# A change to a kernel

A Trainium2 kernel in raw Bass. Each change is traced through the code before it is run; then its result is given, and at the end why.

## The inputs

The reference program's inputs, by name, type and shape:

~~~text
L0_attn_x: float32 [16, 1024, 256]
L0_attn_W_ret: float32 [256, 256]
L0_attn_b_ret: float32 [256]
L0_attn_ln1_scale: float32 [256]
L0_attn_ln1_bias: float32 [256]
L0_attn_W1: float32 [256, 1024]
L0_attn_b1: float32 [1024]
L0_attn_W2: float32 [1024, 256]
L0_attn_b2: float32 [256]
L0_attn_ln2_scale: float32 [256]
L0_attn_ln2_bias: float32 [256]
L0_ffn_W_fc: float32 [1024, 256]
L0_ffn_ln_w: float32 [1024]
L0_ffn_ln_b: float32 [1024]
L0_ffn_W_proj: float32 [256, 1024]
~~~

## The kernel

This version passes the check below. Parts that the changes do not touch are left out, as marked.

~~~python
from contextlib import ExitStack
import concourse.bass as bass
from concourse import mybir
F32 = mybir.dt.float32
F16 = mybir.dt.float16
U32 = mybir.dt.uint32
ALU = mybir.AluOpType
ACT = mybir.ActivationFunctionType
AX_X = mybir.AxisListType.X
P = 128
H = 256
F = 1024
KC = H // P
FC = F // P
TILES = 4
TOK = TILES * P
HALF = 512
NG = 4
LAG = 2
# ... lines 20 to 23 left out
NORM_SCALE = 2.0 ** 10
PART_SCALE = 2.0 ** 14
GATE_SCALE = 2.0 ** 6
EPS = 1e-5
class Step:
    def __init__(self, pair, offset):
        self.pair, self.offset = pair, offset
    def shift(self, n):
        return Step(self.pair, self.offset + n)
    @property
    def parity(self):
        return self.offset % 2
    def value(self, per, n):
        return self.pair * (2 * per) + (self.offset * per + n)
def preln_retention_ffn_ternary_kernel(nc, x, W_ret, b_ret, ln1_scale, ln1_bias, W1, b1, W2, b2,
# ... lines 39 to 44 left out
    with ExitStack() as ctx:
        def sb(name, shape, dt=F32):
            return ctx.enter_context(nc.sbuf_tensor(name, shape, dt))
        def sem(name):
            return ctx.enter_context(nc.semaphore(name))
        wret_hi, wret_lo = sb("wret_hi", [P, KC, H], F16), sb("wret_lo", [P, KC, H], F16)
        w1_hi, w1_lo = sb("w1_hi", [P, KC, F], F16), sb("w1_lo", [P, KC, F], F16)
        w2_hi, w2_lo = sb("w2_hi", [P, FC, H], F16), sb("w2_lo", [P, FC, H], F16)
        qfc = sb("qfc", [P, KC, F], F16)
        qproj = sb("qproj", [P, FC, H], F16)
        wret_raw, w1_raw = sb("wret_raw", [P, KC, H]), sb("w1_raw", [P, KC, F])
        wfc_raw, wproj_raw = sb("wfc_raw", [P, FC, H]), sb("wproj_raw", [P, KC, F])
        bret_col, s1_col, bias1_col = sb("bret_col", [P, KC]), sb("s1_col", [P, KC]), sb("bias1_col", [P, KC])
        b1_col, lnw_col, lnb_col = sb("b1_col", [P, FC]), sb("lnw_col", [P, FC]), sb("lnb_col", [P, FC])
        s1_row, hbias_row, b2_row = sb("s1_row", [P, H]), sb("hbias_row", [P, H]), sb("b2_row", [P, H])
        s2_row, bias2_row = sb("s2_row", [P, H]), sb("bias2_row", [P, H])
        cs_row, bp_row = sb("cs_row", [P, H]), sb("bp_row", [P, H])
        gate_col = sb("gate_col", [P, FC])
        ident, ones = sb("ident", [P, P]), sb("ones", [P, P])
        halves = sb("halves", [P, TOK])
        expo = sb("expo", [P, TILES])
        abs_sum = sb("abs_sum", [P, 2])
        thr, nthr = sb("thr", [P, 2]), sb("nthr", [P, 2])
        peak, peak_all = sb("peak", [P, 5]), sb("peak_all", [P, 5])
        pow2, ipow2 = sb("pow2", [P, 5]), sb("ipow2", [P, 5])
        part_inv = sb("part_inv", [P, 5])
        w1_peak, w1_inv = sb("w1_peak", [P, KC]), sb("w1_inv", [P, KC])
        ret_scale, w1_scale, w2_scale, gate_back = (sb(n, [P, 1]) for n in
                                                    ("ret_scale", "w1_scale", "w2_scale", "gate_back"))
        x_in, x_bias = sb("x_in", [P, 2, TILES, H]), sb("x_bias", [P, 2, TILES, H])
        x0, hs, xhat = sb("x0", [P, TILES, H]), sb("hs", [P, TILES, H]), sb("xhat", [P, TILES, H])
# ... lines 76 to 90 left out
        scratch = [g2[:, 4 * n:4 * n + 4].rearrange("p c n -> p (c n)") for n in range(2)]
        qproj_f = over(y, "p s t n -> p (s t) n")
        w2_raw = over(x1, "p s t n -> p (s t) n")
        lhs_bc = [buffer[:].bitcast(F32).rearrange("p c (e n) -> p (c e) n", n=P)[:, 0:FC] for buffer in (g2T_hi, g2T_lo)]
        LN = ("x", "h", "z", "1")
# ... lines 96 to 99 left out
        rstd = {n: sb(f"rstd_{n}", [P, TILES]) for n in LN + ("g",)}
        g_back = sb("g_back", [P, TILES])
        neg_mean_g, mean_sq, mean2 = (sb(n, [P, TILES]) for n in ("neg_mean_g", "mean_sq", "mean2"))
# ... lines 103 to 109 stand in the diff
        bn_done = {n: sem(f"bn_done_{n}") for n in LN}
        mv_done = {n: sem(f"mv_done_{n}") for n in LN}
        st_ready = {n: sem(f"st_ready_{n}") for n in LN + ("g",)}
        rs_done = {n: sem(f"rs_done_{n}") for n in LN + ("g",)}
        x0_ready, xbias_ready = sem("x0_ready"), sem("xbias_ready")
        x0_transposed, x0_hi, x0_lo = sem("x0_transposed"), sem("x0_hi"), sem("x0_lo")
        gates_ready, tanh_ready, scan_ready = sem("gates_ready"), sem("tanh_ready"), sem("scan_ready")
        ret_back, hs_ready = sem("ret_back"), sem("hs_ready")
        xhat_ready, hmul_done, hres_ready = sem("xhat_ready"), sem("hmul_done"), sem("hres_ready")
        xh_transposed, xh_hi, xh_lo = sem("xh_transposed"), sem("xh_hi"), sem("xh_lo")
        up1, gelu1, g1_hi, g1_lo = sem("up1"), sem("gelu1"), sem("g1_hi"), sem("g1_lo")
        down1, z_ready = sem("down1"), sem("z_ready")
        zn_done, zmul_done, x1_ready = sem("zn_done"), sem("zmul_done"), sem("x1_ready")
        x2_ready, x1b_ready, gback_ready = sem("x2_ready"), sem("x1b_ready"), sem("gback_ready")
        x2_transposed, x2_hi, x2_lo = sem("x2_transposed"), sem("x2_hi"), sem("x2_lo")
        up2, gelu2 = sem("up2"), sem("gelu2")
        g2_hi, g2_lo, squared = sem("g2_hi"), sem("g2_lo"), sem("squared")
        g_added, sq_added = sem("g_added"), sem("sq_added")
# ... lines 128 to 137 stand in the diff
                step(Step(pair, first), middle=True)
                step(Step(pair, first + 1), middle=True)
            for k in range(last, BLOCKS + 2):
                step(Step(0, k))
        def wait_alone(engine, past, past_value, semaphore, value):
            if not isinstance(value, int):
# ... lines 144 to 149 stand in the diff
            engine.wait_ge(done, b.value(FC, c + 1))
            if c > 1:
                engine.wait_ge(added, b.value(FC - 1, c - 1))
            engine.tensor_tensor(g_sum[:, n], src[:, 0] if c == 1 else g_sum[:, n], src[:, c % slots], ALU.add)\
                .then_inc(added, 1)
        def half_pairs(b):
            return b.pair + b.offset // 2
        @block.sync
        def _(sp):
            def load(k):
# ... lines 160 to 170 stand in the diff
                    load(k.shift(3))
                if runs(k, middle, -2):
                    b = k.shift(-2)
                    sp.wait_ge(y_ready, b.value(1, 1))
                    sp.dma_start(out_flat[bass.ts(b.value(1, 0), TOK), :].rearrange("(t p) d -> p t d", p=P),
                                 y[:, b.parity]).then_inc(y_stored[b.parity], 16)
# ... lines 177 to 183 left out
            for s in y_stored:
                sp.wait_ge(s, 16 * BLOCKS // 2)
        @block.gpsimd
        def _(pool):
            pool.memset(ident[:], 0.0).then_inc(pool_setup, 1)
            pool.memset(ones[:], 1.0).then_inc(pool_setup, 1)
            pool.memset(halves[:], 0.5).then_inc(pool_setup, 1)
            pool.memset(expo[:], -0.5).then_inc(pool_setup, 1)
# ... lines 192 to 201 stand in the diff
                wait_alone(pool, pool_setup, 6, rs_done[n], b.value(1, 1))
            def normalise(dst, src, n, done):
                for t in range(TILES):
                    last = pool.tensor_scalar(dst[:, t], src[:, t], neg_mean[n][:, t:t + 1],
                                              rstd[n][:, t:t + 1], ALU.add, ALU.mult)
                last.then_inc(done, 1)
            def over_tiles(row):
                return row[:, None, :].to_broadcast([P, TILES, H])
            def step(k, middle=False):
                if runs(k, middle, -2):
                    b = k.shift(-2)
                    inverse_root("g", b)
                    pool.tensor_scalar(g_back[:], rstd["g"][:], gate_back[:, 0:1], None, ALU.mult)\
                        .then_inc(gback_ready, 1)
                if runs(k, middle, -1):
                    b = k.shift(-1)
                    inverse_root("1", b)
                    normalise(x2, x1[:, b.parity], "1", x2_ready)
                    pool.wait_ge(x2_ready, b.value(1, 1))
                    if not middle and b.offset == 0:
                        pool.wait_ge(dve_setup, SETUP_END)
                    pool.tensor_tensor(x1[:, b.parity], x1[:, b.parity], over_tiles(bp_row), ALU.add)\
# ... lines 224 to 245 stand in the diff
                if runs(k, middle, 0):
                    inverse_root("z", k)
                    normalise(x1[:, k.parity], z, "z", zn_done)
                    pool.wait_ge(zn_done, k.value(1, 1))
                    pool.tensor_tensor(x1[:, k.parity], x1[:, k.parity], over_tiles(s2_row), ALU.mult)\
                        .then_inc(zmul_done, 1)
# ... lines 252 to 280 stand in the diff
                    act.activation(dst[:, m], front[m][:], ACT.Copy).then_inc(done, 1)
            def gelu_second(b, c):
                act.wait_ge(up2, b.value(FC, c + 1))
                act.activation(g2[:, c], ring[c % NG][:], ACT.Gelu, scale=1.0 / NORM_SCALE).then_inc(gelu2, 1)
            def gelu_and_high(k, c):
                g = ring[c % NG]
                act.wait_ge(up1, k.value(FC, c + 1))
                act.activation(g[:], g[:], ACT.Gelu_apprx_tanh, bias=b1_col[:, c:c + 1],
                               scale=w1_scale[:, 0:1]).then_inc(gelu1, 1)
# ... lines 290 to 298 stand in the diff
                        for m in range(KC):
# ... lines 300 to 305 stand in the diff
                    gelu_second(k.shift(-1), 0)
                for c in range(FC):
                    if runs(k, middle, -1):
                        b = k.shift(-1)
                        if c + 1 < FC:
                            gelu_second(b, c + 1)
                        act.wait_ge(gelu2, b.value(FC, c + 1))
                        act.activation(g2T_hi[:, c], g2[:, c], ACT.Copy, scale=gate_col[:, c:c + 1])\
                            .then_inc(g2_hi, 1)
                        if c >= SQ:
                            act.wait_ge(sq_added, b.value(FC - 1, max(c - SQ, 1)))
# ... lines 317 to 323 stand in the diff
            def link(instruction):
                count[0] += 1
                instruction.then_inc(dve_setup, 1)
                dve.wait_ge(dve_setup, count[0])
# ... lines 328 to 406 stand in the diff
                dve.wait_ge(mv_done[n], b.value(1, 1))
# ... lines 408 to 413 stand in the diff
                    dve.tensor_tensor(dst_lo[:, m], front[m][:], dst_hi[:, m], ALU.subtract).then_inc(lo_done, 1)
            def finish(b, middle):
                dve.wait_ge(g_totals, b.value(2, 1))
                dve.tensor_scalar(neg_mean_g[:], front[0][:, 0:TILES], -1.0 / F, None, ALU.mult).then_inc(g_means, 1)
                dve.wait_ge(g_means, b.value(3, 1))
                if middle or b.offset >= 2:
                    dve.wait_ge(y_stored[b.parity], half_pairs(b) * 16)
                dve.wait_ge(down2, b.value(1, 1))
                for t in range(TILES):
                    last = dve.scalar_tensor_tensor(y[:, b.parity, t], cs_row[:], neg_mean_g[:, t:t + 1],
                                                    acc[t // 2][:, t % 2], ALU.mult, ALU.add)
                last.then_inc(centred, 1)
# ... lines 426 to 434 left out
            def finish_out(b):
# ... lines 436 to 438 left out
                for t in range(TILES):
                    last = dve.scalar_tensor_tensor(y[:, b.parity, t], y[:, b.parity, t], g_back[:, t:t + 1],
                                                    x1[:, b.parity, t], ALU.mult, ALU.add)
                last.then_inc(y_ready, 1)
            def step(k, middle=False):
# ... lines 444 to 446 left out
                for c in range(FC):
# ... lines 448 to 455 left out
                    if c == GATES_AT and runs(k, middle, 1):
                        b = k.shift(1)
                        for m in range(KC):
                            dve.wait_ge(tanh_ready, b.value(KC, m + 1))
                            first = b.parity == 0
# ... lines 461 to 467 left out
                    if c == RET_AT and runs(k, middle, 1):
                        b = k.shift(1)
                        for j in range(2):
                            dve.wait_ge(ret_back, b.value(2, j + 1))
                            dve.scalar_tensor_tensor(hs[:, 2 * j:2 * j + 2].rearrange("p t d -> p (t d)"),
                                                     front[j][:], NORM_SCALE / 4,
                                                     x0[:, 2 * j:2 * j + 2].rearrange("p t d -> p (t d)"),
                                                     ALU.mult, ALU.add).then_inc(hs_ready, 1)
                        dve.wait_ge(hs_ready, b.value(2, 2))
                        statistics("h", b, hs, NORM_SCALE ** -2, EPS)
# ... lines 478 to 486 stand in the diff
                    for j in range(2):
                        dve.scalar_tensor_tensor(z[:, 2 * j:2 * j + 2], acc[j][:], w2_scale[:, 0:1],
                                                 h_res[:, k.parity, 2 * j:2 * j + 2], ALU.mult, ALU.add)\
                            .then_inc(z_ready, 1)
                for c in range(FC):
                    if runs(k, middle, -1):
# ... lines 493 to 496 left out
                        dve.scalar_tensor_tensor(g2T_lo[:, c], g2[:, c], gate_col[:, c:c + 1],
                                                 g2T_hi[:, c], ALU.mult, ALU.subtract).then_inc(g2_lo, 1)
                    if c == XHAT_AT and runs(k, middle, 1):
                        low_parts(k.shift(1), xhT_hi, xhT_lo, xh_hi, xh_lo)
# ... lines 501 to 509 stand in the diff
                for m in range(KC):
                    if totals_of:
                        pe.wait_ge(g_means, totals_of.value(3, m + 1))
# ... lines 513 to 545 stand in the diff
                        last = pe.matmul(acc[n][:, 0], lhs_bc[n][:, c], qproj_f[:, c],
                                         start=(c == 0), stop=(c == FC - 1))
                last.then_inc(pe_setup, 1)
                pe.wait_ge(dve_setup, SETUP_END)
            def products(dst, parts, first=True, last=True, **kw):
                for n, (lhsT, rhs) in enumerate(parts):
                    mm = pe.matmul(dst, lhsT, rhs, start=first and n == 0, stop=last and n == len(parts) - 1, **kw)
                return mm
            def up_first(k, c):
                cols = slice(c * P, (c + 1) * P)
                products(ring[c % NG][:], [
                    p for kc in range(KC) for p in ((w1_hi[:, kc, cols], xhT_hi[:, kc]),
                                                    (w1_hi[:, kc, cols], xhT_lo[:, kc]),
                                                    (w1_lo[:, kc, cols], xhT_hi[:, kc]))]).then_inc(up1, 1)
            def down_first(k, c):
                pe.wait_ge(g1_lo, k.value(FC, c + 1))
                for t in range(TILES):
                    cols = slice(t * P, (t + 1) * P)
                    mm = products(acc[t // 2][:, t % 2], ((g1T_hi[:, c, cols], w2_hi[:, c]),
                                                          (g1T_hi[:, c, cols], w2_lo[:, c]),
                                                          (g1T_lo[:, c, cols], w2_hi[:, c])),
                                  first=c == 0 and t % 2 == 0, last=c == FC - 1, skip_group_check=True)
# ... lines 568 to 575 left out
            def totals(b, n):
                pe.wait_ge((g_added, sq_added)[n], b.value(FC - 1, FC - 1))
                for t in range(TILES):
                    last = pe.matmul(front[n][:, t:t + 1], g_sum[:, n, t * P:(t + 1) * P],
                                     ones[:, 0:1], start=t == 0, stop=True, skip_group_check=True)
                last.then_inc(g_totals, 1)
            def down_second(b, c):
                pe.wait_ge(g2_lo, b.value(FC, c + 1))
                for t in range(TILES):
                    cols = slice(t * P, (t + 1) * P)
                    mm = products(acc[t // 2][:, t % 2], ((g2T_hi[:, c, cols], qproj[:, c]),
                                                          (g2T_lo[:, c, cols], qproj[:, c])),
                                  first=c == 0 and t % 2 == 0, last=c == FC - 1, skip_group_check=True)
                if c == FC - 1:
                    mm.then_inc(down2, 1)
            def starts_early(k, middle):
                return middle or k.offset > 1
# ... lines 593 to 606 stand in the diff
                    if c == X0T_AT and runs(k, middle, 1):
# ... lines 608 to 613 stand in the diff
                            products(front[m][:], [
                                p for kc in range(KC) for p in ((wret_hi[:, kc, cols], x0T_hi[:, kc]),
# ... lines 616 to 621 stand in the diff
                        for t in range(TILES):
                            for m in range(KC):
                                mm = pe.transpose(front[t // 2][:, (t % 2) * H + m * P:(t % 2) * H + (m + 1) * P],
# ... lines 625 to 635 stand in the diff
                            pe.wait_ge(x2_lo, k.shift(-1).value(KC, KC))
                        up_second(k.shift(-1), ahead)
                for c in range(EARLY, FC + LAG2):
                    if runs(k, middle, -1):
                        if c < FC:
                            up_second(k.shift(-1), c)
                        if c >= LAG2:
# ... lines 643 to 645 left out
                            if 0 <= ahead < EARLY1 and runs(k, middle, 1) and starts_early(k.shift(1), middle):
                                if ahead == 0:
                                    pe.wait_ge(xh_lo, k.shift(1).value(KC, KC))
# ... lines 649 to 667 stand in the diff
_INS = ["L0_attn_x", "L0_attn_W_ret", "L0_attn_b_ret", "L0_attn_ln1_scale", "L0_attn_ln1_bias", "L0_attn_W1",
        "L0_attn_b1", "L0_attn_W2", "L0_attn_b2", "L0_attn_ln2_scale", "L0_attn_ln2_bias", "L0_ffn_W_fc",
# ... lines 670 to 689 left out
~~~

## The check

Each version is built for the chip and then run in the instruction-level simulator with its race detector on. The run must end, and the outputs must be finite and agree with the reference within bounds. A version can fail by a data race, a semaphore race, a deadlock, NaN or inf, wrong values, a read of memory that it has not written, or a refusal by the build. The simulator fills memory that was never written with NaN and refuses most reads of bytes that still belong to an earlier tile. The race detector takes semaphore waits and drains, with what follows from them, as order. Queue order serves between TensorE's matmuls and transposes, except in the row-tile case below; on another engine it does not order a compute instruction's write after an earlier compute instruction's read, whatever the distance. It also counts as data races, when nothing orders them, two engines on one PSUM bank and 32-partition quadrant, reads included; two matmuls from different row tiles of one tiling mode into one bank and quadrant; and two Pool instructions in which different Q7 cores both read or both write the same 16 partitions, the cores being counted from each operand's start partition. A wait on an engine's compute instruction covers its earlier compute instructions. Most reads of SBUF or PSUM bytes last written under another tensor's name are refused, padding included.

## Change 1, to the kernel above

~~~diff
--- before.py
+++ after.py
@@ -103,7 +103,7 @@
         acc = [ctx.enter_context(nc.psum_tensor(f"acc{j}", [P, 2, H], F32)) for j in range(2)]
         ring = [ctx.enter_context(nc.psum_tensor(f"ring{j}", [P, HALF], F32)) for j in range(NG)]
         front = [ctx.enter_context(nc.psum_tensor(f"front{j}", [P, HALF], F32)) for j in range(2)]
-        w_loaded, q_loaded, v_loaded = sem("w_loaded"), sem("q_loaded"), sem("v_loaded")
+        loaded = {n: sem(f"loaded_{n}") for n in ("W_ret", "W1", "W2", "W_fc_proj", "b_ret", "b1", "ln", "rows")}
         pool_setup, dve_setup, act_setup, pe_setup = (sem(n) for n in
                                                       ("pool_setup", "dve_setup", "act_setup", "pe_setup"))
         x_loaded, y_stored = [sem("x_loaded0"), sem("x_loaded1")], [sem("y_stored0"), sem("y_stored1")]
@@ -128,10 +128,8 @@
         g_totals, g_means, g_diff = sem("g_totals"), sem("g_means"), sem("g_diff")
         down2, centred, y_ready = sem("down2"), sem("centred"), sem("y_ready")
         block = ctx.enter_context(nc.Block())
-        def steps(engine, step, first, between=None):
-            for k in range(-2, first):
-                if k == 1 and between:
-                    between()
+        def steps(engine, step, start, first):
+            for k in range(start, first):
                 step(Step(0, k))
             last = BLOCKS - 2
             with engine.Fori(0, (last - first) // 2) as pair:
@@ -144,6 +142,8 @@
                 engine.compute_val(value)
             engine.wait_ge(past, past_value)
             engine.wait_ge(semaphore, value)
+        def at(k, middle, n):
+            return not middle and k.offset == n
         def runs(k, middle, shift):
             return middle or 0 <= k.offset + shift < BLOCKS
         def add_chunk(engine, b, n, c, src, slots, done, added):
@@ -160,11 +160,11 @@
                 sp.dma_start(x_in[:, k.parity], x_flat[bass.ts(k.value(1, 0), TOK), :]
                              .rearrange("(t p) d -> p t d", p=P)).then_inc(x_loaded[k.parity], 16)
             load(Step(0, 0))
-            for dst, src in ((w1_raw, W1), (w2_raw, W2), (wret_raw, W_ret)):
-                sp.dma_start(dst[:], src.rearrange("(c p) d -> p c d", p=P)).then_inc(w_loaded, 16)
+            for dst, src, name in ((wret_raw, W_ret, "W_ret"), (w1_raw, W1, "W1"), (w2_raw, W2, "W2")):
+                sp.dma_start(dst[:], src.rearrange("(c p) d -> p c d", p=P)).then_inc(loaded[name], 16)
             load(Step(0, 1))
             for dst, src in ((wfc_raw, W_fc), (wproj_raw, W_proj)):
-                sp.dma_start(dst[:], src.rearrange("(c p) d -> p c d", p=P)).then_inc(q_loaded, 16)
+                sp.dma_start(dst[:], src.rearrange("(c p) d -> p c d", p=P)).then_inc(loaded["W_fc_proj"], 16)
             def step(k, middle=False):
                 if runs(k, middle, 3) and runs(k, middle, 1):
                     sp.wait_ge(xbias_ready, k.shift(1).value(1, 1))
@@ -192,10 +192,10 @@
             pool.wait_ge(pool_setup, 4)
             pool.affine_select(out=ident[:], in_=ident[:], compare_op=ALU.not_equal, fill=1.0,
                                base=0, pattern=[[-1, P]], channel_multiplier=1).then_inc(pool_setup, 1)
-            pool.wait_ge(dve_setup, PEAKS)
-            pool.partition_all_reduce(peak_all[:], peak[:], P, bass.bass_isa.ReduceOp.max)\
-                .then_inc(pool_setup, 1)
-            pool.wait_ge(dve_setup, SCALES)
+            def over_partitions(n0, n1, count):
+                pool.wait_ge(dve_setup, count)
+                pool.partition_all_reduce(peak_all[:, n0:n1], peak[:, n0:n1], P, bass.bass_isa.ReduceOp.max)\
+                    .then_inc(pool_setup, 1)
             def inverse_root(n, b):
                 pool.wait_ge(st_ready[n], b.value(1, 1))
                 pool.tensor_tensor(rstd[n][:], var_eps[n][:], expo[:], ALU.pow).then_inc(rs_done[n], 1)
@@ -224,22 +224,28 @@
                         .then_inc(x1b_ready, 1)
                 if runs(k, middle, 1):
                     b = k.shift(1)
-                    if not middle and b.offset == 0:
+                    if at(k, middle, -1):
                         pool.wait_ge(x_loaded[0], 16)
+                        pool.wait_ge(loaded["rows"], 16 * 5)
                     pool.tensor_tensor(x_bias[:, b.parity], x_in[:, b.parity], over_tiles(bias2_row), ALU.add)\
                         .then_inc(xbias_ready, 1)
                     inverse_root("h", b)
                     normalise(xhat, hs, "h", xhat_ready)
+                if runs(k, middle, 2):
+                    b = k.shift(2)
+                    inverse_root("x", b)
+                    normalise(x0, x_in[:, b.parity], "x", x0_ready)
+                if at(k, middle, -1):
+                    over_partitions(4, 5, B1_PEAK)
+                    pool.wait_ge(dve_setup, ROWS)
+                if runs(k, middle, 1):
+                    b = k.shift(1)
                     pool.wait_ge(xhat_ready, b.value(1, 1))
                     pool.tensor_tensor(h_res[:, b.parity], xhat[:], over_tiles(s1_row), ALU.mult)\
                         .then_inc(hmul_done, 1)
                     pool.wait_ge(hmul_done, b.value(1, 1))
                     pool.tensor_tensor(h_res[:, b.parity], h_res[:, b.parity], over_tiles(hbias_row), ALU.add)\
                         .then_inc(hres_ready, 1)
-                if runs(k, middle, 2):
-                    b = k.shift(2)
-                    inverse_root("x", b)
-                    normalise(x0, x_in[:, b.parity], "x", x0_ready)
                 if runs(k, middle, -1):
                     for c in range(1, FC):
                         add_chunk(pool, k.shift(-1), 1, c, square, SQ, squared, sq_added)
@@ -252,29 +258,42 @@
                     pool.wait_ge(zmul_done, k.value(1, 1))
                     pool.tensor_tensor(x1[:, k.parity], x1[:, k.parity], x_bias[:, k.parity], ALU.add)\
                         .then_inc(x1_ready, 1)
-            steps(pool, step, 2)
+            over_partitions(0, 1, 1)
+            step(Step(0, -2))
+            over_partitions(1, 4, W_PEAKS)
+            steps(pool, step, -1, 2)
         @block.scalar
         def _(act):
-            cols = ((s1_col, ln1_scale), (bias1_col, ln1_bias), (b1_col, b1), (lnw_col, ln_w), (lnb_col, ln_b),
-                    (bret_col, b_ret))
+            cols = ((bret_col, b_ret, "b_ret"), (s1_col, ln1_scale, "b1"), (bias1_col, ln1_bias, "b1"),
+                    (b1_col, b1, "b1"), (lnw_col, ln_w, "ln"), (lnb_col, ln_b, "ln"))
             rows = ((s1_row, ln1_scale), (hbias_row, ln1_bias), (b2_row, b2), (s2_row, ln2_scale),
                     (bias2_row, ln2_bias))
-            for dst, src in cols:
+            for dst, src, name in cols:
                 with nc.allow_non_contiguous_dma("a few hundred elements, once"):
-                    act.dma_start(dst[:], src.rearrange("(c p) -> p c", p=P)).then_inc(v_loaded, 16)
+                    act.dma_start(dst[:], src.rearrange("(c p) -> p c", p=P)).then_inc(loaded[name], 16)
             for dst, src in rows:
-                act.dma_start(dst[:], src.partition_broadcast(P)).then_inc(v_loaded, 16)
-            act.wait_ge(w_loaded, 16 * 3)
-            act.wait_ge(dve_setup, SCALES)
+                act.dma_start(dst[:], src.partition_broadcast(P)).then_inc(loaded["rows"], 16)
+            act.wait_ge(loaded["W_ret"], 16)
+            act.wait_ge(dve_setup, RET_SCALES)
             act.activation(wret_hi[:], wret_raw[:], ACT.Copy, scale=part_inv[:, 0:1]).then_inc(act_setup, 1)
-            for kc in range(KC):
-                act.activation(w1_hi[:, kc], w1_raw[:, kc], ACT.Copy, scale=w1_inv[:, kc:kc + 1])\
-                    .then_inc(act_setup, 1)
-            act.activation(w2_hi[:], w2_raw, ACT.Copy, scale=part_inv[:, 2:3]).then_inc(act_setup, 1)
-            act.wait_ge(q_loaded, 16 * 2)
-            for n, raw in enumerate((wfc_raw, wproj_raw)):
-                act.activation(scratch[n], raw[:].rearrange("p c d -> p (c d)"), ACT.Abs,
-                               accum_out=abs_sum[:, n:n + 1]).then_inc(act_setup, 1)
+            def weights_high():
+                act.wait_ge(dve_setup, W_SCALES)
+                act.wait_ge(loaded["W1"], 16)
+                for kc in range(KC):
+                    act.activation(w1_hi[:, kc], w1_raw[:, kc], ACT.Copy, scale=w1_inv[:, kc:kc + 1])\
+                        .then_inc(act_setup, 1)
+                act.wait_ge(loaded["W2"], 16)
+                act.activation(w2_hi[:], w2_raw, ACT.Copy, scale=part_inv[:, 2:3]).then_inc(act_setup, 1)
+                act.wait_ge(loaded["W_fc_proj"], 16 * 2)
+                for n, raw in enumerate((wfc_raw, wproj_raw)):
+                    act.activation(scratch[n], raw[:].rearrange("p c d -> p (c d)"), ACT.Abs,
+                                   accum_out=abs_sum[:, n:n + 1]).then_inc(act_setup, 1)
+            def ternary_back(first, last):
+                for n in range(first, last):
+                    act.wait_ge(pe_setup, PE_SUMS + n + 1)
+                    dst = (qfc[:, n // 2, (n % 2) * HALF:(n % 2 + 1) * HALF] if n < 4 else
+                           qproj[:, 2 * (n - 4):2 * (n - 4) + 2].rearrange("p c d -> p (c d)"))
+                    act.activation(dst, front[n % 2][:], ACT.Copy).then_inc(act_setup, 1)
             def high_parts(b, dst, transposed, done):
                 for m in range(KC):
                     act.wait_ge(transposed, b.value(KC, m + 1))
@@ -290,9 +309,17 @@
                 act.wait_ge(gelu1, k.value(FC, c + 1))
                 act.activation(g1T_hi[:, c], g[:], ACT.Copy, scale=part_inv[:, 4:5]).then_inc(g1_hi, 1)
             def step(k, middle=False):
+                if at(k, middle, 0):
+                    act.wait_ge(dve_setup, ALL_SCALES)
                 for c in range(FC):
                     if runs(k, middle, 0):
                         gelu_and_high(k, c)
+                    if at(k, middle, 0) and c == 6:
+                        ternary_back(0, 2)
+                    if at(k, middle, 0) and c == 7:
+                        ternary_back(2, 8)
+                        act.wait_ge(act_setup, ACT_BANKS)
+                        act.activation(qproj_f, qproj[:], ACT.Copy).then_inc(act_setup, 1)
                     if c == X0T_AT and runs(k, middle, 1):
                         high_parts(k.shift(1), x0T_hi, x0_transposed, x0_hi)
                     if c == GATES_AT and runs(k, middle, 1):
@@ -300,6 +327,8 @@
                             act.wait_ge(gates_ready, k.shift(1).value(KC, m + 1))
                             act.activation(tanh[:, m], front[m][:], ACT.Tanh, bias=bret_col[:, m:m + 1],
                                            scale=ret_scale[:, 0:1]).then_inc(tanh_ready, 1)
+                        if at(k, middle, -1):
+                            weights_high()
                     if c == X2T_AT and runs(k, middle, -1):
                         high_parts(k.shift(-1), x2T_hi, x2_transposed, x2_hi)
                 if runs(k, middle, -1):
@@ -317,7 +346,7 @@
                         act.activation(square[:, c % SQ], g2[:, c], ACT.Square).then_inc(squared, 1)
                     if c == XHAT_AT and runs(k, middle, 1):
                         high_parts(k.shift(1), xhT_hi, xh_transposed, xh_hi)
-            steps(act, step, 2)
+            steps(act, step, -1, 2)
         @block.vector
         def _(dve):
             count = [0]
@@ -328,79 +357,92 @@
             def largest(n, src):
                 link(dve.tensor_reduce(out=peak[:, n:n + 1], in_=src, axis=AX_X, op=ALU.max,
                                        apply_absolute_value=True))
-            dve.wait_ge(v_loaded, 16 * 11)
-            dve.wait_ge(w_loaded, 16 * 3)
-            link(dve.tensor_reduce(out=w1_peak[:], in_=w1_raw[:], axis=AX_X, op=ALU.max,
-                                   apply_absolute_value=True))
-            link(dve.tensor_tensor(w1_peak[:], w1_peak[:], s1_col[:], ALU.mult))
-            dve.wait_ge(pe_setup, PE_BIAS)
-            link(dve.tensor_tensor(b1_col[:], front[0][:, 0:FC], b1_col[:], ALU.add))
-            for n, src in enumerate((wret_raw[:].rearrange("p c n -> p (c n)"), w1_peak[:],
-                                     w2_raw.rearrange("p c n -> p (c n)"), lnw_col[:], b1_col[:])):
-                largest(n, src)
-            assert count[0] == PEAKS
-            dve.wait_ge(pool_setup, 6)
-            link(dve.scalar_tensor_tensor(peak_all[:, 4:5], peak_all[:, 1:2], float(H), peak_all[:, 4:5],
-                                          ALU.mult, ALU.add))
-            link(dve.tensor_scalar(peak_all[:], peak_all[:], 2.0 ** -60, None, ALU.max))
-            link(dve.tensor_single_scalar(pow2[:].bitcast(U32), peak_all[:].bitcast(U32), 0x7F800000,
-                                          ALU.bitwise_and))
-            link(dve.reciprocal(ipow2[:], pow2[:]))
-            link(dve.tensor_scalar(part_inv[:], ipow2[:], PART_SCALE, None, ALU.mult))
-            link(dve.tensor_scalar(w1_inv[:], s1_col[:], part_inv[:, 1:2], None, ALU.mult))
-            link(dve.tensor_scalar(ret_scale[:], pow2[:, 0:1], 0.5 / (NORM_SCALE * PART_SCALE), None, ALU.mult))
-            link(dve.tensor_scalar(w1_scale[:], pow2[:, 1:2], 1.0 / (NORM_SCALE * PART_SCALE), None, ALU.mult))
-            link(dve.tensor_scalar(w2_scale[:], pow2[:, 2:3], pow2[:, 4:5], None, ALU.mult))
-            link(dve.tensor_scalar(w2_scale[:], w2_scale[:], PART_SCALE ** -2, None, ALU.mult))
-            link(dve.tensor_scalar(gate_back[:], pow2[:, 3:4], 1.0 / GATE_SCALE, None, ALU.mult))
-            link(dve.tensor_scalar(gate_col[:], lnw_col[:], ipow2[:, 3:4], GATE_SCALE, ALU.mult, ALU.mult))
-            link(dve.tensor_scalar(bret_col[:], bret_col[:], 0.5, None, ALU.mult))
-            link(dve.tensor_scalar(s1_row[:], s1_row[:], 1.0 / NORM_SCALE, None, ALU.mult))
-            link(dve.tensor_tensor(hbias_row[:], hbias_row[:], b2_row[:], ALU.add))
-            assert count[0] == SCALES
-            dve.wait_ge(act_setup, 1)
-            link(dve.scalar_tensor_tensor(wret_lo[:], wret_raw[:], part_inv[:, 0:1], wret_hi[:],
-                                          ALU.mult, ALU.subtract))
-            for kc in range(KC):
-                dve.wait_ge(act_setup, 2 + kc)
-                link(dve.scalar_tensor_tensor(w1_lo[:, kc], w1_raw[:, kc], w1_inv[:, kc:kc + 1], w1_hi[:, kc],
+            def powers(n0, n1):
+                link(dve.tensor_scalar(peak_all[:, n0:n1], peak_all[:, n0:n1], 2.0 ** -60, None, ALU.max))
+                link(dve.tensor_single_scalar(pow2[:, n0:n1].bitcast(U32), peak_all[:, n0:n1].bitcast(U32),
+                                              0x7F800000, ALU.bitwise_and))
+                link(dve.reciprocal(ipow2[:, n0:n1], pow2[:, n0:n1]))
+                link(dve.tensor_scalar(part_inv[:, n0:n1], ipow2[:, n0:n1], PART_SCALE, None, ALU.mult))
+            def retention_weights():
+                dve.wait_ge(pool_setup, 6)
+                powers(0, 1)
+                link(dve.tensor_scalar(ret_scale[:], pow2[:, 0:1], 0.5 / (NORM_SCALE * PART_SCALE), None, ALU.mult))
+                dve.wait_ge(loaded["b_ret"], 16)
+                link(dve.tensor_scalar(bret_col[:], bret_col[:], 0.5, None, ALU.mult))
+                assert count[0] == RET_SCALES
+                dve.wait_ge(act_setup, 1)
+                link(dve.scalar_tensor_tensor(wret_lo[:], wret_raw[:], part_inv[:, 0:1], wret_hi[:],
                                               ALU.mult, ALU.subtract))
-            dve.wait_ge(act_setup, 2 + KC)
-            link(dve.scalar_tensor_tensor(w2_lo[:], w2_raw, part_inv[:, 2:3], w2_hi[:], ALU.mult, ALU.subtract))
-            assert count[0] == PARTS
-            def ternary():
+                assert count[0] == RET_PARTS
+                dve.wait_ge(loaded["W1"], 16)
+                dve.wait_ge(loaded["b1"], 16 * 3)
+                link(dve.tensor_reduce(out=w1_peak[:], in_=w1_raw[:], axis=AX_X, op=ALU.max,
+                                       apply_absolute_value=True))
+                link(dve.tensor_tensor(w1_peak[:], w1_peak[:], s1_col[:], ALU.mult))
+            def ffn_scales():
+                largest(1, w1_peak[:])
+                dve.wait_ge(loaded["W2"], 16)
+                largest(2, w2_raw.rearrange("p c n -> p (c n)"))
+                dve.wait_ge(loaded["ln"], 16 * 2)
+                largest(3, lnw_col[:])
+                assert count[0] == W_PEAKS
+                dve.wait_ge(pool_setup, 7)
+                powers(1, 4)
+                link(dve.tensor_scalar(w1_inv[:], s1_col[:], part_inv[:, 1:2], None, ALU.mult))
+                link(dve.tensor_scalar(w1_scale[:], pow2[:, 1:2], 1.0 / (NORM_SCALE * PART_SCALE), None, ALU.mult))
+                link(dve.tensor_scalar(gate_back[:], pow2[:, 3:4], 1.0 / GATE_SCALE, None, ALU.mult))
+                link(dve.tensor_scalar(gate_col[:], lnw_col[:], ipow2[:, 3:4], GATE_SCALE, ALU.mult, ALU.mult))
+                assert count[0] == W_SCALES
+            def weights_low():
+                for kc in range(KC):
+                    dve.wait_ge(act_setup, 2 + kc)
+                    link(dve.scalar_tensor_tensor(w1_lo[:, kc], w1_raw[:, kc], w1_inv[:, kc:kc + 1], w1_hi[:, kc],
+                                                  ALU.mult, ALU.subtract))
+                assert count[0] == W1_PARTS
+                dve.wait_ge(act_setup, 2 + KC)
+                link(dve.scalar_tensor_tensor(w2_lo[:], w2_raw, part_inv[:, 2:3], w2_hi[:], ALU.mult, ALU.subtract))
+                assert count[0] == W2_PARTS
+                dve.wait_ge(loaded["rows"], 16 * 5)
+                link(dve.tensor_scalar(s1_row[:], s1_row[:], 1.0 / NORM_SCALE, None, ALU.mult))
+                link(dve.tensor_tensor(hbias_row[:], hbias_row[:], b2_row[:], ALU.add))
+                assert count[0] == ROWS
+            def bias_scales():
+                dve.wait_ge(pe_setup, PE_BIAS)
+                link(dve.tensor_tensor(b1_col[:], ring[1][:, 0:FC], b1_col[:], ALU.add))
+                largest(4, b1_col[:])
+                assert count[0] == B1_PEAK
+                dve.wait_ge(pool_setup, 8)
+                link(dve.scalar_tensor_tensor(peak_all[:, 4:5], peak_all[:, 1:2], float(H), peak_all[:, 4:5],
+                                              ALU.mult, ALU.add))
+                powers(4, 5)
+                link(dve.tensor_scalar(w2_scale[:], pow2[:, 2:3], pow2[:, 4:5], None, ALU.mult))
+                link(dve.tensor_scalar(w2_scale[:], w2_scale[:], PART_SCALE ** -2, None, ALU.mult))
+                assert count[0] == ALL_SCALES
+            def thresholds():
                 dve.wait_ge(pe_setup, PE_SUMS)
-                link(dve.tensor_scalar(thr[:], ring[0][:, 0:2], 0.5 / (H * F), 0.5e-6, ALU.mult, ALU.add))
+                link(dve.tensor_scalar(thr[:], ring[3][:, 0:2], 0.5 / (H * F), 0.5e-6, ALU.mult, ALU.add))
                 link(dve.tensor_scalar(nthr[:], thr[:], -1.0, None, ALU.mult))
-                for n, raw in enumerate((wfc_raw, wproj_raw)):
-                    flat = raw[:].rearrange("p c d -> p (c d)")
-                    link(dve.tensor_scalar(scratch[n], flat, nthr[:, n:n + 1], None, ALU.is_lt))
-                    link(dve.scalar_tensor_tensor(flat, flat, thr[:, n:n + 1], scratch[n],
-                                                  ALU.is_gt, ALU.subtract))
-                assert count[0] == TERNARY
+                assert count[0] == THRESHOLDS
+            def below(n):
+                flat = (wfc_raw, wproj_raw)[n][:].rearrange("p c d -> p (c d)")
+                link(dve.tensor_scalar(scratch[n], flat, nthr[:, n:n + 1], None, ALU.is_lt))
+            def above(n):
+                flat = (wfc_raw, wproj_raw)[n][:].rearrange("p c d -> p (c d)")
+                link(dve.scalar_tensor_tensor(flat, flat, thr[:, n:n + 1], scratch[n], ALU.is_gt, ALU.subtract))
+                assert count[0] == (TERNARY_FC, TERNARY_PROJ)[n]
+            def broadcast(n):
                 for c in range(FC):
-                    link(dve.tensor_scalar(lhs_bc[0][:, c], ones[:], gate_col[:, c:c + 1], None, ALU.mult))
-                    link(dve.tensor_scalar(lhs_bc[1][:, c], ones[:], lnb_col[:, c:c + 1], None, ALU.mult))
-                assert count[0] == TERNARY + 2 * FC
-            def ternary_back():
-                for n in range(4):
-                    dve.wait_ge(pe_setup, PE_SUMS + n + 1)
-                    kc, c0 = n // 2, 4 * (n % 2)
-                    link(dve.tensor_copy(qfc[:, kc, c0 * P:(c0 + 4) * P], ring[n][:]))
-                for n in range(4):
-                    dve.wait_ge(pe_setup, PE_SUMS + 4 + n + 1)
-                    link(dve.tensor_copy(qproj[:, 2 * n:2 * n + 2].rearrange("p c d -> p (c d)"), ring[n][:]))
-                    link(dve.tensor_copy(qproj_f[:, 2 * n:2 * n + 2].rearrange("p c d -> p (c d)"), ring[n][:]))
-                assert count[0] == BACK
-                dve.wait_ge(pe_setup, PE_ROWS)
-                link(dve.tensor_copy(cs_row[:], acc[0][:, 0]))
-                link(dve.tensor_copy(bp_row[:], acc[1][:, 0]))
-                assert count[0] == SETUP_END
+                    link(dve.tensor_scalar(lhs_bc[n][:, c], ones[:], (gate_col, lnb_col)[n][:, c:c + 1],
+                                           None, ALU.mult))
+            setup_parts = {(-1, X0T_AT): [ffn_scales], (-1, RET_AT): [weights_low],
+                           (0, 0): [thresholds, lambda: below(0)], (0, 1): [lambda: above(0)],
+                           (0, 2): [lambda: below(1)], (0, 4): [lambda: above(1)],
+                           (0, 6): [lambda: broadcast(0)], (0, 7): [lambda: broadcast(1)]}
             def statistics(n, b, src, var_scale, eps):
                 for t in range(TILES):
                     last = dve.bn_stats(bn[n][:, t], src[:, t])
                 last.then_inc(bn_done[n], 1)
-                wait_alone(dve, dve_setup, PARTS, bn_done[n], b.value(1, 1))
+                wait_alone(dve, dve_setup, SETUP_END, bn_done[n], b.value(1, 1))
                 for t in range(TILES):
                     last = dve.bn_aggr(mv[n][:, t], bn[n][:, t])
                 last.then_inc(mv_done[n], 1)
@@ -408,6 +450,9 @@
                 dve.tensor_scalar(neg_mean[n][:], mv[n][:, :, 0], -1.0, None, ALU.mult)
                 dve.tensor_scalar(var_eps[n][:], mv[n][:, :, 1], var_scale, eps, ALU.mult, ALU.add)\
                     .then_inc(st_ready[n], 1)
+            def statistics_x(b):
+                dve.wait_ge(x_loaded[b.parity], half_pairs(b) * 16 + 16)
+                statistics("x", b, x_in[:, b.parity], NORM_SCALE ** -2, EPS * NORM_SCALE ** -2)
             def low_parts(b, dst_hi, dst_lo, hi_done, lo_done):
                 for m in range(KC):
                     dve.wait_ge(hi_done, b.value(KC, m + 1))
@@ -478,9 +523,15 @@
                     if c == X2T_AT and runs(k, middle, -1):
                         low_parts(k.shift(-1), x2T_hi, x2T_lo, x2_hi, x2_lo)
                     if c == STATX_AT and runs(k, middle, 2):
-                        b = k.shift(2)
-                        dve.wait_ge(x_loaded[b.parity], half_pairs(b) * 16 + 16)
-                        statistics("x", b, x_in[:, b.parity], NORM_SCALE ** -2, EPS * NORM_SCALE ** -2)
+                        statistics_x(k.shift(2))
+                    if not middle:
+                        for part in setup_parts.get((k.offset, c), ()):
+                            part()
+                    if at(k, middle, 1) and c == 1:
+                        dve.wait_ge(pe_setup, PE_ROWS)
+                        link(dve.tensor_copy(cs_row[:], acc[0][:, 0]))
+                        link(dve.tensor_copy(bp_row[:], acc[1][:, 0]))
+                        assert count[0] == SETUP_END
                 if runs(k, middle, 0):
                     dve.wait_ge(down1, k.value(1, 1))
                     dve.wait_ge(hres_ready, k.value(1, 1))
@@ -501,9 +552,13 @@
                     if c == STATZ_AT and runs(k, middle, 0):
                         dve.wait_ge(z_ready, k.value(2, 2))
                         statistics("z", k, z, 1.0, EPS)
-                if not middle and k.offset == -1:
-                    ternary()
-            steps(dve, step, 4, ternary_back)
+                if at(k, middle, -1):
+                    bias_scales()
+            dve.wait_ge(loaded["W_ret"], 16)
+            largest(0, wret_raw[:].rearrange("p c n -> p (c n)"))
+            statistics_x(Step(0, 0))
+            retention_weights()
+            steps(dve, step, -1, 4)
         @block.tensor
         def _(pe):
             def transposes(src, done, totals_of=None):
@@ -513,33 +568,34 @@
                     for t in range(TILES):
                         last = pe.transpose(front[m][:, t * P:(t + 1) * P], src[:, t, m * P:(m + 1) * P], ident[:])
                     last.then_inc(done, 1)
-            pe.wait_ge(w_loaded, 16 * 3)
-            pe.wait_ge(v_loaded, 16 * 11)
-            pe.wait_ge(pool_setup, 5)
-            for c in range(FC):
-                for kc in range(KC):
-                    last = pe.matmul(front[0][:, c:c + 1], w1_raw[:, kc, c * P:(c + 1) * P], bias1_col[:, kc:kc + 1],
-                                     start=(kc == 0), stop=(kc == KC - 1))
-            last.then_inc(pe_setup, 1)
-            pe.wait_ge(act_setup, 2 + KC + 2)
-            pe.matmul(ring[0][:, 0:2], ones[:], abs_sum[:], start=True, stop=True).then_inc(pe_setup, 1)
-            pe.wait_ge(dve_setup, PARTS)
-            def ternary():
-                pe.wait_ge(dve_setup, TERNARY)
-                for kc in range(KC):
-                    for c0 in (0, 4):
-                        for c in range(c0, c0 + 4):
-                            last = pe.transpose(ring[2 * kc + c0 // 4][:, (c - c0) * P:(c - c0 + 1) * P],
-                                                wfc_raw[:, c, kc * P:(kc + 1) * P], ident[:])
-                        last.then_inc(pe_setup, 1)
-                for n in range(4):
-                    pe.wait_ge(dve_setup, TERNARY + 2 * FC + n + 1)
-                    for c in (2 * n, 2 * n + 1):
-                        for kc in range(KC):
-                            last = pe.transpose(ring[n][:, ((c % 2) * KC + kc) * P:((c % 2) * KC + kc + 1) * P],
-                                                wproj_raw[:, kc, c * P:(c + 1) * P], ident[:])
+            def bias_products(c0, c1):
+                pe.wait_ge(loaded["W1"], 16)
+                pe.wait_ge(loaded["b1"], 16 * 3)
+                for c in range(c0, c1):
+                    for kc in range(KC):
+                        last = pe.matmul(ring[1][:, c:c + 1], w1_raw[:, kc, c * P:(c + 1) * P],
+                                         bias1_col[:, kc:kc + 1], start=(kc == 0), stop=(kc == KC - 1))
+                if c1 == FC:
                     last.then_inc(pe_setup, 1)
-                pe.wait_ge(dve_setup, BACK)
+            def ternary_transposes(n):
+                if n == 0:
+                    pe.wait_ge(hs_ready, 2 * 2)
+                if n in (0, 4):
+                    pe.wait_ge(dve_setup, (TERNARY_FC, TERNARY_PROJ)[n // 4])
+                if n >= 2:
+                    pe.wait_ge(act_setup, ACT_SUMS + n - 1)
+                for i in range(4):
+                    if n < 4:
+                        kc, c = n // 2, 4 * (n % 2) + i
+                        src = wfc_raw[:, c, kc * P:(kc + 1) * P]
+                    else:
+                        c, kc = 2 * (n - 4) + i // KC, i % KC
+                        src = wproj_raw[:, kc, c * P:(c + 1) * P]
+                    last = pe.transpose(front[n % 2][:, i * P:(i + 1) * P], src, ident[:])
+                last.then_inc(pe_setup, 1)
+            def ternary_rows():
+                pe.wait_ge(act_setup, ACT_BANKS + 1)
+                pe.wait_ge(dve_setup, BROADCASTS)
                 pe.wait_ge(z_ready, 2)
                 for n in range(2):
                     for c in range(FC):
@@ -593,14 +649,20 @@
             def step(k, middle=False):
                 if runs(k, middle, 0) and not starts_early(k, middle):
                     pe.wait_ge(xh_lo, k.value(KC, KC))
-                if not middle and k.offset == 0:
-                    pe.wait_ge(dve_setup, PARTS + 1)
+                if at(k, middle, 0):
+                    pe.wait_ge(dve_setup, W1_PARTS)
                 for c in range(FC + LAG):
+                    if at(k, middle, 0) and c in (1, 3):
+                        pe.wait_ge(dve_setup, B1_PEAK if c == 1 else THRESHOLDS)
                     if c < FC and runs(k, middle, 0) and not (c < EARLY1 and starts_early(k, middle)):
                         up_first(k, c)
                     if c >= LAG and runs(k, middle, 0):
                         if c == LAG and (middle or k.offset >= 2):
                             pe.wait_ge(centred, k.shift(-2).value(1, 1))
+                        if at(k, middle, 0) and c == LAG:
+                            pe.wait_ge(dve_setup, W2_PARTS)
+                        if at(k, middle, 1) and c == LAG:
+                            ternary_rows()
                         down_first(k, c - LAG)
                     if c in TOTALS_AT and runs(k, middle, -2):
                         totals(k.shift(-2), TOTALS_AT.index(c))
@@ -608,6 +670,8 @@
                         pe.wait_ge(x0_ready, k.shift(1).value(1, 1))
                         transposes(x0, x0_transposed, k.shift(-2) if runs(k, middle, -2) else None)
                     if c == GATES_AT and runs(k, middle, 1):
+                        if at(k, middle, -1):
+                            pe.wait_ge(dve_setup, RET_PARTS)
                         pe.wait_ge(x0_lo, k.shift(1).value(KC, KC))
                         for m in range(KC):
                             cols = slice(m * P, (m + 1) * P)
@@ -616,6 +680,8 @@
                                                                 (wret_hi[:, kc, cols], x0T_lo[:, kc]),
                                                                 (wret_lo[:, kc, cols], x0T_hi[:, kc]))])\
                                 .then_inc(gates_ready, 1)
+                        if at(k, middle, -1):
+                            bias_products(0, FC // 2)
                     if c == RET_AT and runs(k, middle, 1):
                         b = k.shift(1)
                         pe.wait_ge(scan_ready, b.value(KC, KC))
@@ -625,11 +691,16 @@
                                                   ret[:, b.parity, m, t * P:(t + 1) * P], ident[:])
                             if t % 2:
                                 mm.then_inc(ret_back, 1)
+                        if at(k, middle, -1):
+                            bias_products(FC // 2, FC)
                     if c == X2T_AT and runs(k, middle, -1):
                         if runs(k, middle, 1):
                             pe.wait_ge(hs_ready, k.shift(1).value(2, 2))
                         pe.wait_ge(x2_ready, k.shift(-1).value(1, 1))
                         transposes(x2, x2_transposed)
+                    if at(k, middle, 0) and c >= FC - 2:
+                        ternary_transposes(2 * (c - FC + 2))
+                        ternary_transposes(2 * (c - FC + 2) + 1)
                     ahead = c - (FC + LAG - 1 - EARLY)
                     if 0 <= ahead < EARLY and runs(k, middle, -1):
                         if ahead == 0:
@@ -649,19 +720,36 @@
                                 up_first(k.shift(1), ahead)
                             down_second(k.shift(-1), c - LAG2)
                     if c == XHAT_AT and runs(k, middle, 1):
+                        if at(k, middle, 0):
+                            pe.wait_ge(act_setup, ACT_BANKS)
                         pe.wait_ge(xhat_ready, k.shift(1).value(1, 1))
                         transposes(xhat, xh_transposed)
-            steps(pe, step, 2, ternary)
+                        if at(k, middle, -1):
+                            pe.wait_ge(act_setup, ACT_SUMS)
+                            pe.matmul(ring[3][:, 0:2], ones[:], abs_sum[:], start=True, stop=True)\
+                                .then_inc(pe_setup, 1)
+            pe.wait_ge(pool_setup, 5)
+            steps(pe, step, -1, 2)
 X0T_AT, GATES_AT, STAT1_AT, RET_AT, X2T_AT = 1, 3, 2, 5, 6
 TOTALS_AT = (0, 1)
 FINISH_AT, STATX_AT = 3, 4
-XHAT_AT, STATZ_AT = 3, 7
-PEAKS = 3 + 5
-SCALES = PEAKS + 15
-PARTS = SCALES + 2 + KC
-TERNARY = PARTS + 6
-BACK = TERNARY + 2 * FC + 4 + 8
-SETUP_END = BACK + 2
+XHAT_AT, STATZ_AT = 2, 7
+RET_SCALES = 7
+RET_PARTS = RET_SCALES + 1
+W_PEAKS = RET_PARTS + 2 + 3
+W_SCALES = W_PEAKS + 4 + 4
+W1_PARTS = W_SCALES + KC
+W2_PARTS = W1_PARTS + 1
+ROWS = W2_PARTS + 2
+B1_PEAK = ROWS + 2
+ALL_SCALES = B1_PEAK + 1 + 4 + 2
+THRESHOLDS = ALL_SCALES + 2
+TERNARY_FC = THRESHOLDS + 2
+TERNARY_PROJ = TERNARY_FC + 2
+BROADCASTS = TERNARY_PROJ + 2 * FC
+SETUP_END = BROADCASTS + 2
+ACT_SUMS = 1 + KC + 1 + 2
+ACT_BANKS = ACT_SUMS + 8
 PE_BIAS = 1
 PE_SUMS = 2
 PE_ROWS = PE_SUMS + 8 + 1
~~~

### Trace

1. Inventory, in the diff's order.
 - Semaphores: `w_loaded, q_loaded, v_loaded` become the dict `loaded`, with eight semaphores.
 - `steps` takes `start, first` and loses `between`. A helper `at` is added.
 - SP: the weight loads are reordered (W_ret first) and use the new semaphores.
 - Pool: one `partition_all_reduce` becomes `over_partitions` on column ranges 0:1, 1:4 and 4:5 of `peak`/`peak_all`. The x normalise moves ahead of the `h_res` work, and waits on `rows`, `B1_PEAK` and `ROWS` are added.
 - ACT: the column loads are reordered. `weights_high` goes into step -1 and `ternary_back` (front banks to `qfc`/`qproj`) into step 0.
 - DVE: setup is cut into functions, most of them run from `setup_parts`. `wait_alone` in `statistics` changes from `PARTS` to `SETUP_END`. `statistics_x` is called before `retention_weights()`.
 - PE: bias products go to `ring[1]`, sums to `ring[3]`, ternary transposes to `front`, rows to `acc`.
 - Constants: new counts, and `XHAT_AT` goes from 3 to 2.

2. Do the counts of `dve_setup` agree with the asserts? `largest(0)` gives 1. `powers(0, 1)` gives 5, `ret_scale` 6, `bret_col` 7 = RET_SCALES, and `wret_lo` 8 = RET_PARTS. The two `w1_peak` links give 10 and three `largest` calls 13 = W_PEAKS. Four powers and four scales give 21 = W_SCALES. Then W1_PARTS is 23, W2_PARTS 24, ROWS 26, B1_PEAK 28, ALL_SCALES 35, THRESHOLDS 37, TERNARY_FC 39, TERNARY_PROJ 41, BROADCASTS 57 and SETUP_END 59. In trace order, step -1 runs `ffn_scales` at c=1, `weights_low` at c=5 and `bias_scales` at its end. Step 0 runs the ternary parts and step 1 the row copies. The asserts hold.

3. Pool's `pool_setup`: four memsets and the select give 5. `over_partitions(0, 1, 1)` waits for `dve_setup` 1 and gives 6, the range 1:4 gives 7, and 4:5 gives 8. DVE waits for 6, 7 and 8 in that order. Pool's own `wait_alone(pool, pool_setup, 6, rs_done[n], ...)` first stands in `step(Step(0, -2))`, after the increment to 6 was issued by the same engine, and that increment needs only `dve_setup` >= 1. So that wait can be met.

4. What does `wait_alone` do with its second and third arguments? The printed body is `engine.compute_val(value)` under the `if not isinstance(value, int)`, then, one level out, `engine.wait_ge(past, past_value)` and `engine.wait_ge(semaphore, value)`. The `past` wait therefore holds for integer values also. It is a real wait, so `past_value` must be reachable without anything that follows on the waiting engine.

5. Is `SETUP_END` reachable at the first `statistics`? The DVE program begins
 `dve.wait_ge(loaded["W_ret"], 16)`, `largest(0, ...)`, `statistics_x(Step(0, 0))`, `retention_weights()`, `steps(dve, step, -1, 4)`.
 - `largest(0)` calls `link`, which increments `dve_setup` to 1 and waits for 1.
 - `statistics_x` waits for `x_loaded[0]` >= 16, which `load(Step(0, 0))` on SP meets.
 - Four `bn_stats` follow, the last with `.then_inc(bn_done["x"], 1)`.
 - Then comes `wait_alone(dve, dve_setup, SETUP_END, bn_done[n], b.value(1, 1))`: wait for `dve_setup` >= 59.
 At this point `dve_setup` is 1.

6. Can another engine raise `dve_setup` to 59? The printed increments stand in `link`, which is `instruction.then_inc(dve_setup, 1)` on DVE instructions. Pool, ACT and PE only wait on it. The remaining 58 increments come from `retention_weights`, `ffn_scales`, `weights_low`, `bias_scales`, the ternary parts and the copies of `cs_row`/`bp_row`, all later in DVE's own stream. The last two need `at(k, middle, 1)`. DVE's sequencer does not pass the wait, so none of them issues. The stall does not depend on the schedule.

7. Did the earlier version have the same wait safely? There the wait was for `PARTS`, and `assert count[0] == PARTS` stood before the steps that call `statistics`, so the count had already been reached on the same engine. Here the setup is spread over steps -1, 0 and 1 while the constant became the end of all of it. Had the first call passed, the h statistics in step -1 would meet the same wait with at most 21 reached. The value is wrong for more than one call.

8. What do the other engines do meanwhile? ACT stops at `act.wait_ge(dve_setup, RET_SCALES)`, 7 against 1. Pool passes `over_partitions(0, 1, 1)` and stops at `st_ready["x"]` inside `inverse_root("x", b)`. PE passes `pool_setup` 5 and stops at `x0_ready`. SP waits at some step for `xbias_ready`, which needs Pool. Every chain ends at DVE.

9. Could a race or a bad read be met first? Before the stop there are DMA loads into distinct buffers, the Pool memsets and select, `largest(0)` behind `loaded["W_ret"]`, `bn_stats` behind `x_loaded[0]`, and the reduce on column 0 behind `dve_setup` 1. The reduce reads only `peak[:, 0:1]`, which is written. Five `rows` DMAs share one semaphore, but every wait asks for 80, the full total. By the Trainium skill's DMA page only the full count shows that the data landed, and the full count is what is used. The three `b1` loads (48), two `ln` loads (32) and two `W_fc_proj` loads (32) are likewise waited in full.

10. Could the build refuse first? `steps` now has four required parameters. The printed calls on Pool, ACT, DVE and PE pass them. How SP walks its steps is in lines left out, so nothing is concluded from them. The added operands are ordinary: GpSimd touches no PSUM, ACT reads `front` and writes SBUF, and transposes of 4-byte data go to `front`.

11. The later parts, briefly. `front` is reused by `ternary_transposes(0)` after `hs_ready` 4, block 1's second half, which frees both front banks. n >= 2 waits `ACT_SUMS + n - 1`, that is ACT's read of n-2. `ternary_rows` waits for `z_ready` 2 before writing `acc`. These close, but are not reached.

12. Weighing: one fault is certain on every schedule. DVE waits for 59 on a semaphore that its own later instructions raise, with 1 reached. Nothing found comes before it. The forecast is that the run stops without ending, as a deadlock.

Verdict before the run: it deadlocks (chance of passing: 3 in 100).

### Result

The version deadlocked.

~~~text
DeadlockException: Deadlock detected!
simulate(): machine quiescent with 27 timeline(s) still parked — deadlock:
  core 0 I-1345: parked on SemWait { wait: SyncWait { sync_type: semaphore, id: 109, ant_name: Some("dve_setup"), wait_mode: sem_ge_imm, wait_value: Some(59), wait_reg: None }, receive_overhead_ns: 11 }
  core 0 I-147: parked on SemWait { wait: SyncWait { sync_type: semaphore, id: 124, ant_name: Some("st_ready_x"), wait_mode: sem_ge_imm, wait_value: Some(1), wait_reg: None }, receive_overhead_ns: 35 }
  core 0 I-2852: parked on SemWait { wait: SyncWait { sync_type: semaphore, id: 134, ant_name: Some("x0_ready"), wait_mode: sem_ge_imm, wait_value: Some(1), wait_reg: None }, receive_overhead_ns: 29 }
[cut]
~~~

## Trying a fix

Step 5 found it: I-1345 waits in `statistics` for `dve_setup` 59 with 1 reached; `st_ready_x` and `x0_ready` wait behind it. The message is cut. The guard needs a count already reached at every call: 1, from `largest(0)`. Pool's 6 is already reachable.

~~~diff
--- before.py
+++ after.py
@@ -443,5 +443,5 @@
                     last = dve.bn_stats(bn[n][:, t], src[:, t])
                 last.then_inc(bn_done[n], 1)
-                wait_alone(dve, dve_setup, SETUP_END, bn_done[n], b.value(1, 1))
+                wait_alone(dve, dve_setup, 1, bn_done[n], b.value(1, 1))
                 for t in range(TILES):
                     last = dve.bn_aggr(mv[n][:, t], bn[n][:, t])
~~~

`link` has already waited for count 1 before the first `statistics_x`, so the guard holds there and at every later call, while `bn_done` still orders `bn_aggr` after `bn_stats`. No count moves. The consumers of setup results keep their own waits. The risk is a second fault in the spread setup, in the reuse of `front`, `ring` and `acc`, or in left-out lines; the printed waits there appear to close. Chance of passing: 85 in 100.

The patched version passed the check.

The pass confirms that the wait for 59 was the fault, and that step 11's later parts close in the simulator; the patched version was not run on a chip. The patch cures the fault and gives up no part of the change: `bn_aggr` still waits for `bn_done`.

## Why change 1 failed

The deciding rule comes from the code: an engine may not wait for a count that only its own later instructions produce. Before the change the wait in `statistics` asked for `PARTS`, and `assert count[0] == PARTS` stood before the steps began, so `link` had already waited for that count.

A chip would hang too, since the Trainium skill's page on debugging hangs names unsatisfiable semaphore waits as a cause of kernel hangs. No chip was run.

The trace in hindsight. The forecast was right. Steps 5 and 6 decided it, and they hold. Recounting the constants gives the same values as step 2. The result settles the wait value, and shows the `st_ready_x` and `x0_ready` waits of step 8. The cut message shows neither the ACT nor the SP wait. Step 8's remark on SP leans partly on left-out lines, and step 10 leaves SP's call open for the same reason. The trace named no second fault, and the run of the patched version showed none.

To carry over. When setup work is split across later steps, recheck each wait on its progress counter, at the first call as well as later ones. Where the engine that waits is the only one that raises the counter, the instructions that it issues before the wait must bring the counter to the value. Where another engine raises it, the increments that the value needs must not depend on anything after the wait.
